# A change to a kernel

A Trainium2 kernel in raw Bass. Each change is traced through the code before it is run; then its result is given, and at the end why.

## The inputs

The reference program's inputs, by name, type and shape:

~~~text
x: float32 [8, 56, 128]
ctx_1024: float32 [8, 1500, 128]
g_xattn: float32 [1]
g_ffn: float32 [1]
L0_xattn_w_q: float32 [128, 1024]
L0_xattn_w_k: float32 [128, 1024]
L0_xattn_w_v: float32 [128, 1024]
L0_xattn_w_o: float32 [1024, 128]
L0_ffn_router_w: float32 [128, 14]
L0_ffn_rms_w: float32 [14, 128]
L0_ffn_w1: float32 [14, 128, 256]
L0_ffn_w2: float32 [14, 256, 128]
L0_ffn_rms_w_s: float32 [2, 128]
L0_ffn_w1_s: float32 [2, 128, 256]
L0_ffn_w2_s: float32 [2, 256, 128]
~~~

## The kernel

This version passes the check below. Parts that the changes do not touch are left out, as marked.

~~~python
from contextlib import ExitStack
# ... lines 2 to 7 stand in the diff
AX = mybir.AxisListType
B, Q, D = 8, 56, 128
KEYS = 1500
HEADS, HEAD = 16, 64
INNER = HEADS * HEAD
ROUTED, SHARED, HIDDEN = 14, 2, 256
EXPERTS = ROUTED + SHARED
TOKENS = B * Q
P = 128
PAIRS = B // 2
ROWS = 2 * Q
SLOT = 64
BANK = 512
KC = 12
KP = KEYS // KC
# ... lines 23 to 26 left out
LN_EPS = 1e-5
RMS_EPS = 1.1920929e-07
# ... lines 29 to 33 left out
RING_JOBS = (
    ["wkT0", "wkT1", "wqT0", "wqT1", "ctxT"]
    + [f"A{g}" for g in range(GROUPS)]
    + [f"K{s}" for s in range(4)] + ["xnT"] + [f"K{s}" for s in range(4, HEADS)]
    + ["wvT0", "wvT1"] + [f"M{g}" for g in range(GROUPS)]
)
for _t in range(PAIRS):
# ... lines 41 to 46 stand in the diff
G_BATCH_STEPS = 1 + HEADS * G_HEAD_STEPS
ACT_JOBS = [j for n, j in enumerate(RING_JOBS) if j[0] in "PC" or (n % 2 == 0 and j != "xnT")]
DVE_JOBS = [j for j in RING_JOBS if j not in ACT_JOBS]
def build(nc, A, out):
    ctx = ExitStack()
    with ctx:
        def sb(name, shape, dt=FP32):
            return ctx.enter_context(nc.sbuf_tensor(name, shape, dt))
        def pb(name, shape, dt=FP32):
            return ctx.enter_context(nc.psum_tensor(name, shape, dt))
        def sem(name):
# ... lines 58 to 64 stand in the diff
        wvT = wkT
        A_T = sb("A_T", [P, HEADS, D])
        M = sb("M", [P, HEADS, D])
        x_rows = sb("x_rows", [ROWS, PAIRS, D])
        xn_rows = sb("xn_rows", [ROWS, PAIRS, D])
# ... lines 70 to 78 left out
        hidden = [hidden_slots[:, s, :, :] for s in range(2)]
        square_junk = hidden_slots[:, :, :, :].rearrange("p s c n -> p (s c n)")
        ident = sb("ident", [P, P])
# ... lines 82 to 86 left out
        ln_stats = sb("ln_stats", [ROWS, PAIRS, 6])
        ln_mv = sb("ln_mv", [ROWS, PAIRS, 2])
        ln_var = sb("ln_var", [ROWS, PAIRS])
        ln_rstd = sb("ln_rstd", [ROWS, PAIRS])
        minus_half = sb("minus_half", [ROWS, PAIRS])
        gate_col = sb("gate_col", [P, 2])
        tanh_col = sb("tanh_col", [P, 2])
# ... lines 94 to 97 left out
        guard_ok = sb("guard_ok", [1, 1], INT32)
        x1 = sb("x1", [ROWS, PAIRS, D])
        router_w = sb("router_w", [P, ROUTED])
        rms_rows = sb("rms_rows", [EXPERTS, D])
# ... lines 102 to 114 stand in the diff
        rank = sb("rank", [ROWS, PAIRS, ROUTED])
        hit = [sb(f"hit{i}", [ROWS, PAIRS, ROUTED]) for i in range(2)]
        tie = [sb(f"tie{i}", [ROWS, PAIRS, ROUTED]) for i in range(2)]
        pick = [sb(f"pick{i}", [ROWS, PAIRS, ROUTED]) for i in range(2)]
        rest = sb("rest", [ROWS, PAIRS, ROUTED])
# ... lines 120 to 124 left out
        top_sum = sb("top_sum", [ROWS, PAIRS])
        gate_den = sb("gate_den", [ROWS, PAIRS])
# ... lines 127 to 133 stand in the diff
        prob_space = probs[:, :, :, :].rearrange("p s h k -> p (s h k)")
        mix_space = mixT[:, :, :].rearrange("p h n -> p (h n)")
        g_ctx = lay(key_space, 0, KP, KC * D).rearrange("p (c d) -> p c d", c=KC)
# ... lines 137 to 148 left out
        g_attn_dram = nc.dram_tensor("g_attn_dram", [TOKENS, D], FP32, kind="Internal").ap()
        ring = pb("ring", [P, RING_BANKS, BANK])
# ... lines 151 to 156 stand in the diff
            ring_filled act_drained dve_drained vector_steps
# ... lines 158 to 166 stand in the diff
            g_stored g_loaded g_x1_ready""".split()
        S = {n: sem(n) for n in names}
        ctx_loaded = [sem(f"ctx_loaded{b}") for b in range(B)]
        def bank_of(job):
            return RING_JOBS.index(job) % RING_BANKS
        def evacuated(job):
            if job in ACT_JOBS:
                return S["act_drained"], ACT_JOBS.index(job) + 1
            return S["dve_drained"], DVE_JOBS.index(job) + 1
        def wait_bank_free(pe, job):
            n = RING_JOBS.index(job)
            if n >= RING_BANKS:
                pe.wait_ge(*evacuated(RING_JOBS[n - RING_BANKS]))
        def wait_filled(eng, job):
            eng.wait_ge(S["ring_filled"], RING_JOBS.index(job) + 1)
        def bank(job, cols=BANK, rows=P):
            return ring[0:rows, bank_of(job), 0:cols]
        def evacuation(job):
            kind = job.rstrip("0123456789.")
            if kind in ("wkT", "wqT", "wvT"):
                dst = {"wkT": wkT, "wqT": wqT, "wvT": wvT}[kind]
# ... lines 188 to 193 left out
            if kind in "AM":
                g = int(job[1:])
                dst = {"A": A_T, "M": M}[kind]
# ... lines 197 to 203 left out
            bb, half = int(job.split(".")[1]), int(job.split(".")[2])
            return (mixT[:, 8 * half:8 * half + 8, bb * Q:bb * Q + Q],
                    bank(job, 8 * Q).rearrange("p (h q) -> p h q", h=8))
        block = ctx.enter_context(nc.Block())
        @block.sync
# ... lines 209 to 217 stand in the diff
                    .then_inc(ctx_loaded[b], 16)
            sp.dma_start(w1[:, 0:SHARED, :], A["L0_ffn_w1_s"].rearrange("e p f -> p e f"))\
                .then_inc(S["w1_loaded"], 16)
            sp.dma_start(w2[:, 0:SHARED, :, :],
                         A["L0_ffn_w2_s"].rearrange("e (c p) n -> p e c n", p=P))\
                .then_inc(S["w2_loaded"], 16)
            sp.dma_start(w1[:, SHARED:EXPERTS, :], A["L0_ffn_w1"].rearrange("e p f -> p e f"))\
                .then_inc(S["w1_loaded"], 16)
            sp.dma_start(w2[:, SHARED:EXPERTS, :, :],
                         A["L0_ffn_w2"].rearrange("e (c p) n -> p e c n", p=P))\
                .then_inc(S["w2_loaded"], 16)
# ... lines 229 to 235 stand in the diff
            nc.gpsimd.memset(ident[:, :], 0.0).then_inc(S["ident_zero"], 1)
            nc.gpsimd.memset(minus_half[:, :], -0.5)
            pool.wait_ge(S["ident_zero"], 1)
            nc.gpsimd.affine_select(out=ident[:, :], in_=ident[:, :], compare_op=ALU.not_equal,
# ... lines 240 to 256 left out
            nc.gpsimd.affine_select(out=causal_all[:, :, :], in_=causal_all[:, :, :],
                                    compare_op=ALU.is_ge, fill=MASKED, base=0,
                                    pattern=[[-1, KC], [-KC, 5]], channel_multiplier=1)\
# ... lines 260 to 301 stand in the diff
                wait_bank_free(pe, job)
                for i in range(4):
                    c = 4 * n + i
                    last = nc.tensor.transpose(ring[:, bank_of(job), i * P:(i + 1) * P],
                                               src[:, c * P:(c + 1) * P], ident[:, :])
                last.then_inc(S["ring_filled"], 1)
# ... lines 308 to 318 left out
            last.then_inc(S["ring_filled"], 1)
            for g in range(GROUPS):
# ... lines 321 to 323 left out
                wait_bank_free(pe, f"A{g}")
# ... lines 325 to 330 left out
                last.then_inc(S["ring_filled"], 1)
            def project_keys(s):
                job = f"K{s}"
                if s % 4 == 0:
                    pe.wait_ge(*evacuated(f"A{s // 4}"))
# ... lines 336 to 338 left out
                nc.tensor.matmul(ring[:, bank_of(job), 0:B * Q], A_T[:, s, :], ctx_headT[:, :],
                                 start=True, stop=True).then_inc(S["ring_filled"], 1)
# ... lines 341 to 347 left out
            last.then_inc(S["ring_filled"], 1)
            for s in range(4, HEADS):
                project_keys(s)
            def scores(t):
# ... lines 352 to 355 left out
                for half in range(2):
                    if t == 0:
                        pe.wait_ge(*evacuated(f"K{8 * half + 7}"))
                        pe.wait_ge(*evacuated(f"K{8 * half + 6}"))
# ... lines 360 to 366 left out
            def transpose_probs(t):
                pe.wait_ge(S["probs_ready"], t + 1)
                for g in range(GROUPS):
# ... lines 370 to 374 left out
                    last.then_inc(S["ring_filled"], 1)
            def mix_context(t):
                for half in range(2):
                    pe.wait_ge(*evacuated(f"P{t}.{2 * half}"))
                    pe.wait_ge(*evacuated(f"P{t}.{2 * half + 1}"))
                    for bb in range(2):
                        job = f"C{t}.{bb}.{half}"
                        wait_bank_free(pe, job)
                        nc.tensor.matmul(ring[:, bank_of(job), 0:8 * Q], ctx_head[:, 2 * t + bb, :],
                                         probsT[:, 8 * half:8 * half + 8, bb * Q:(bb + 1) * Q],
                                         start=True, stop=True).then_inc(S["ring_filled"], 1)
            def attention_out(t):
# ... lines 387 to 389 left out
                else:
                    pe.wait_ge(S["x1_ready"], t)
# ... lines 392 to 399 left out
            pe.wait_ge(S["wv_loaded"], 16)
# ... lines 401 to 403 left out
            for g in range(GROUPS):
# ... lines 405 to 413 left out
                last.then_inc(S["ring_filled"], 1)
            pe.wait_ge(S["rms_loaded"], 32)
            nc.tensor.transpose(misc_ps[:, 0:EXPERTS], rms_rows[:, :], ident[0:EXPERTS, 0:EXPERTS])\
                .then_inc(S["rms_filled"], 1)
            for t in range(PAIRS):
                if t + 1 < PAIRS:
# ... lines 420 to 435 stand in the diff
                    for c in range(KC):
                        last = nc.tensor.transpose(ring[:, c // 4, (c % 4) * KP:(c % 4 + 1) * KP],
                                                   g_ctx[:, c, :], ident[0:KP, 0:KP])
                    last.then_inc(S["g_ctxT_filled"], 1)
                    with pe.Fori(0, HEADS) as h:
# ... lines 441 to 466 left out
                        pe.wait_ge(S["g_mix_ready"], n + 1)
                        nc.tensor.matmul(misc_ps[0:Q, 0:D], g_mixT[:, :],
# ... lines 469 to 510 stand in the diff
                for u in range(4):
                    e = i * 4 + (LOOP_FROM + u)
# ... lines 513 to 530 stand in the diff
                          A["x"].rearrange("b q d -> (b q) d").rearrange("(t p) d -> p t d", p=ROWS))\
                .then_inc(S["x_loaded"], 16)
# ... lines 533 to 546 stand in the diff
                        dst, src = evacuation(job)
                        wait_filled(act, job)
                        nc.scalar.activation(dst, src, ACT.Copy).then_inc(S["act_drained"], 1)
            def square_sum(n, column, src):
                if n:
                    act.wait_ge(S["squares_done"], n)
                rows, cols = src.shape[0], src.shape[1]
# ... lines 554 to 556 left out
            def context_squares(batches):
                for b in batches:
                    act.wait_ge(ctx_loaded[b], 16)
                    square_sum(GROUPS + b, GROUPS + b, ctx_all[:, b, :])
            def softmax_exp(t):
                act.wait_ge(S["shifted_ready"], t + 1)
                nc.scalar.activation(probs[:, t % 2, :, :], probs[:, t % 2, :, :], ACT.Exp)\
# ... lines 564 to 584 stand in the diff
                with act.Fori(0, B) as b:
                    act.wait_ge(S["g_ctxT_filled"], b + 1)
                    nc.scalar.activation(g_ctxT.rearrange("p (k n) -> p k n", k=3),
                                         ring[:, 0:3, 0:4 * KP], ACT.Copy)\
# ... lines 589 to 608 left out
                    act.dma_start(g_attn_dram[bass.ds(b * Q, Q), :], g_acc[:, :])\
                        .then_inc(S["g_stored"], 16)
                act.wait_ge(S["g_stored"], 16 * B)
# ... lines 612 to 619 stand in the diff
            def silu(slot):
                nc.scalar.activation(hidden[slot], ring[:, 2 * slot:2 * slot + 2, 0:TOKENS],
                                     ACT.Silu).then_inc(S["hidden_ready"], 1)
            for e in range(LOOP_FROM):
                act.wait_ge(S["hidden_filled"], e + 1)
                if e >= 2:
                    act.wait_ge(S["expert_done"], e - 1)
                silu(e % 2)
            with act.Fori(0, LOOP_STEPS) as i:
                for u in range(4):
                    e = i * 4 + (LOOP_FROM + u)
                    act.wait_ge(S["hidden_filled"], e + 1)
                    act.wait_ge(S["expert_done"], e - 1)
                    silu((LOOP_FROM + u) % 2)
            act.wait_ge(S["hidden_filled"], EXPERTS)
            act.wait_ge(S["expert_done"], EXPERTS - 2)
            silu((EXPERTS - 1) % 2)
        @block.vector
        def _(dve):
            steps = [0]
            def then_wait(instruction):
                steps[0] += 1
                instruction.then_inc(S["vector_steps"], 1)
                dve.wait_ge(S["vector_steps"], steps[0])
            def evacuate_own(jobs):
                for job in jobs:
                    if job in DVE_JOBS:
                        dst, src = evacuation(job)
                        wait_filled(dve, job)
                        nc.vector.tensor_copy(dst, src).then_inc(S["dve_drained"], 1)
            def moments(rows):
                for t in range(PAIRS):
                    last = nc.vector.bn_stats(ln_stats[:, t, :], rows[:, t, :])
                then_wait(last)
# ... lines 654 to 659 stand in the diff
                .then_inc(S["ln1_var_ready"], 1)
            cut = [RING_JOBS.index(j) for j in ("K0", "wvT0", "P0.0")]
            evacuate_own(RING_JOBS[:cut[0]])
# ... lines 663 to 670 left out
            def softmax_shift(t):
                p = probs[:, t % 2, :, :]
                if t >= 2:
                    dve.wait_ge(S["ring_filled"], RING_JOBS.index(f"P{t - 2}.{GROUPS - 1}") + 1)
                for half in range(2):
                    dve.wait_ge(S["scores_ready"], 2 * t + half + 1)
                    nc.vector.scalar_tensor_tensor(
# ... lines 678 to 680 left out
                        op0=ALU.mult, op1=ALU.add).then_inc(S["scores_read"], 1)
                dve.wait_ge(S["scores_read"], 2 * t + 2)
                then_wait(nc.vector.tensor_reduce(row_max[:, :], p, AX.X, ALU.max))
                nc.vector.tensor_tensor(p, p, row_max[:, :].unsqueeze(2).to_broadcast([P, HEADS, Q]),
                                        ALU.subtract).then_inc(S["shifted_ready"], 1)
            def softmax_normalise(t):
                p = probs[:, t % 2, :, :]
                dve.wait_ge(S["exp_ready"], t + 1)
                then_wait(nc.vector.tensor_reduce(row_sum[:, :], p, AX.X, ALU.add))
                then_wait(nc.vector.reciprocal(row_inv[:, :], row_sum[:, :]))
                nc.vector.tensor_tensor(p, p, row_inv[:, :].unsqueeze(2).to_broadcast([P, HEADS, Q]),
                                        ALU.mult).then_inc(S["probs_ready"], 1)
            def first_residual(t):
                dve.wait_ge(S["attn_done"], t + 1)
                nc.vector.scalar_tensor_tensor(out=x1[:, t, :], in0=attn_ps[0:ROWS, 0:D],
# ... lines 696 to 716 stand in the diff
                        AX.X, ALU.max))
                    then_wait(nc.vector.tensor_tensor(guard_prod[:, :], guard_pair[:, 0:1],
# ... lines 719 to 727 stand in the diff
                    nc.vector.tensor_copy(g_xnT[:, :], xnT[:, bass.ds(b, 1), 0:Q]
                                          .rearrange("p a q -> p (a q)"))
                    nc.vector.tensor_copy(g_ctx.rearrange("p c d -> p (c d)"),
                                          ctx_all[:, bass.ds(b, 1), :].rearrange("p a n -> p (a n)"))\
                        .then_inc(S["g_batch_ready"], 1)
                    with dve.Fori(0, HEADS) as h:
# ... lines 734 to 739 left out
                        nc.vector.tensor_scalar(g_prob.rearrange("p (k n) -> p k n", k=3),
                                                ring[0:Q, 0:3, 0:4 * KP], SCALE, MASKED,
                                                ALU.mult, ALU.add).then_inc(S["g_vector_steps"], 1)
                        dve.wait_ge(S["g_vector_steps"], done + 1)
                        for k in range(3):
                            src = ring[0:Q, k, 0:4 * KP].rearrange("p (c n) -> p c n", c=4)
                            dst = g_prob[:, k * 4 * KP:(k + 1) * 4 * KP]
# ... lines 747 to 765 left out
                for t in range(PAIRS):
                    last = nc.vector.scalar_tensor_tensor(
                        out=x1[:, t, :], in0=attn_all[:, t, :], scalar=tanh_col[0:ROWS, 0:1],
# ... lines 769 to 791 stand in the diff
                wide(ratio), ALU.mult))
            then_wait(nc.vector.tensor_reduce(logit_max[:, :], logits[:, :, :], AX.X, ALU.max))
            nc.vector.tensor_tensor(shifted[:, :, :], logits[:, :, :], wide(logit_max), ALU.subtract)\
                .then_inc(S["logits_ready"], 1)
            dve.wait_ge(S["router_exp_ready"], 1)
            dve.wait_ge(S["moe_consts_ready"], 1)
            nc.vector.tensor_reduce(exp_sum[:, :], expo[:, :, :], AX.X, ALU.add)
            for i, values in enumerate((expo, rest)):
                then_wait(nc.vector.tensor_reduce(top[i][:, :], values[:, :, :], AX.X, ALU.max))
                then_wait(nc.vector.tensor_tensor(hit[i][:, :, :], values[:, :, :], wide(top[i]),
                                                  ALU.is_ge))
                then_wait(nc.vector.tensor_tensor(tie[i][:, :, :], hit[i][:, :, :], rank[:, :, :],
                                                  ALU.mult))
                then_wait(nc.vector.tensor_reduce(best_rank[i][:, :], tie[i][:, :, :], AX.X, ALU.max))
                then_wait(nc.vector.tensor_tensor(pick[i][:, :, :], tie[i][:, :, :],
                                                  wide(best_rank[i]), ALU.is_equal))
                if i == 0:
                    then_wait(nc.vector.scalar_tensor_tensor(
                        out=rest[:, :, :], in0=pick[0][:, :, :], scalar=-2.0, in1=expo[:, :, :],
                        op0=ALU.mult, op1=ALU.add))
            then_wait(nc.vector.tensor_tensor(pick[0][:, :, :], pick[0][:, :, :], pick[1][:, :, :],
                                              ALU.add))
            then_wait(nc.vector.tensor_tensor(chosen[:, :, :], pick[0][:, :, :], expo[:, :, :],
                                              ALU.mult))
            then_wait(nc.vector.tensor_reduce(top_sum[:, :], chosen[:, :, :], AX.X, ALU.add))
            then_wait(nc.vector.scalar_tensor_tensor(out=gate_den[:, :], in0=exp_sum[:, :],
# ... lines 818 to 837 stand in the diff
                add_expert(e % 2, static_gate(e))
            with dve.Fori(0, LOOP_STEPS) as i:
                for u in range(4):
                    e = i * 4 + (LOOP_FROM + u)
                    dve.wait_ge(S["expert_done"], e + 1)
# ... lines 843 to 856 stand in the diff
        "L0_ffn_rms_w_s", "L0_ffn_w1_s", "L0_ffn_w2_s"]
def kernel(**inputs):
# ... lines 859 to 873 left out
~~~

## The check

Each version is built for the chip and then run in the instruction-level simulator with its race detector on. The run must end, and the outputs must be finite and agree with the reference within bounds. A version can fail by a data race, a semaphore race, a deadlock, NaN or inf, wrong values, a read of memory that it has not written, or a refusal by the build. The simulator fills memory that was never written with NaN and refuses most reads of bytes that still belong to an earlier tile.

## Change 1, to the kernel above

~~~diff
--- before.py
+++ after.py
@@ -2,6 +2,7 @@
 import concourse.bass as bass
 from concourse import mybir
 FP32 = mybir.dt.float32
+FP32R = mybir.dt.float32r
 INT32 = mybir.dt.int32
 ACT = mybir.ActivationFunctionType
 ALU = mybir.AluOpType
@@ -41,6 +42,8 @@
     RING_JOBS += [f"P{_t}.{g}" for g in range(GROUPS)]
     RING_JOBS += [f"C{_t}.{bb}.{half}" for half in range(2) for bb in range(2)]
 RING_BANKS = 4
+WARM_PRODUCTS = 8
+GUARD_AT = PAIRS - 2
 LOOP_FROM = 3
 LOOP_STEPS = (EXPERTS - LOOP_FROM - 1) // 4
 G_HEAD_STEPS = 4
@@ -58,7 +61,7 @@
             return ctx.enter_context(nc.semaphore(name))
         wq = sb("wq", [P, INNER])
         wk = sb("wk", [P, INNER])
-        wv = sb("wv", [P, INNER])
+        wv = wk
         wo = sb("wo", [P, CHUNKS, D])
         wqT = sb("wqT", [P, CHUNKS, D])
         wkT = sb("wkT", [P, CHUNKS, D])
@@ -102,13 +105,21 @@
         rms_cols = sb("rms_cols", [P, EXPERTS])
         w1 = sb("w1", [P, EXPERTS, HIDDEN])
         w2 = sb("w2", [P, EXPERTS, 2, D])
-        w1_scaled = [sb(f"w1_scaled{s}", [P, HIDDEN]) for s in range(2)]
-        pow_base = sb("pow_base", [ROWS, 3, PAIRS])
-        pow_exp = sb("pow_exp", [ROWS, 3, PAIRS])
-        pow_out = sb("pow_out", [ROWS, 3, PAIRS])
+        w1_full = sb("w1_full", [P, HIDDEN])
+        w1_hi = [sb(f"w1_hi{s}", [P, HIDDEN], FP32R) for s in range(2)]
+        w1_lo = [sb(f"w1_lo{s}", [P, HIDDEN], FP32R) for s in range(2)]
+        h_base = sb("h_base", [ROWS, PAIRS])
+        h_scale = sb("h_scale", [ROWS, PAIRS])
+        ln2_var = sb("ln2_var", [ROWS, PAIRS])
+        ln2_inv = sb("ln2_inv", [ROWS, PAIRS])
+        ratio_square = sb("ratio_square", [ROWS, PAIRS])
+        half = sb("half", [ROWS, PAIRS])
+        warm = sb("warm", [P, P])
         ratio = sb("ratio", [ROWS, PAIRS])
         h_rows = sb("h_rows", [ROWS, PAIRS, D])
         hT = sb("hT", [P, TOKENS])
+        hT_hi = sb("hT_hi", [P, TOKENS], FP32R)
+        hT_lo = sb("hT_lo", [P, TOKENS], FP32R)
         logits = sb("logits", [ROWS, PAIRS, ROUTED])
         shifted = sb("shifted", [ROWS, PAIRS, ROUTED])
         expo = sb("expo", [ROWS, PAIRS, ROUTED])
@@ -127,7 +138,6 @@
         gate_inv = sb("gate_inv", [ROWS, PAIRS])
         gates = sb("gates", [ROWS, EXPERTS, PAIRS])
         moe = sb("moe", [ROWS, PAIRS, D])
-        result = sb("result", [ROWS, PAIRS, D])
         def lay(space, at, rows, n):
             return space[0:rows, at:at + n]
         key_space = keyproj[:, :, :].rearrange("p h n -> p (h n)")
@@ -151,6 +161,11 @@
         score_ps = pb("score_ps", [P, 2, BANK])
         attn_ps = pb("attn_ps", [P, BANK])
         misc_ps = pb("misc_ps", [P, BANK])
+        first_tiles = (PAIRS - 1) * ROWS
+        h_parts = [(range(PAIRS - 1), slice(0, first_tiles), misc_ps),
+                   ([PAIRS - 1], slice(first_tiles, TOKENS), attn_ps)]
+        last_tiles = [bank_tile[0:ROWS, 0:D] for bank_tile in
+                      (score_ps[:, (EXPERTS - 1) % 2, :], misc_ps[:, :], attn_ps[:, :], ring[:, 0, :])]
         names = """wk_loaded wq_loaded wv_loaded wo_loaded x_loaded ctx_head_loaded gates_loaded
             router_loaded rms_loaded w1_loaded w2_loaded
             ident_zero ident_ready causal_zero causal_slots causal_ready slots_zero moe_consts_ready
@@ -158,9 +173,10 @@
             ln1_var_ready ln1_rstd_ready xn_ready tanh_ready
             scores_ready scores_read shifted_ready exp_ready probs_ready attn_done x1_ready
             squares_done guard_max_ready guard_rows_ready guard_ready
-            pow_base_ready pow_ready h_ready hT_filled hT_ready rms_filled rms_ready
+            warm_ready table_loaded h_base_ready h_scale_ready g_h_scale_ready g_h_ready g_moment_steps ratio_square_ready
+            ratio_ready h_ready hT_filled hT_ready hT_full_ready hT_hi_ready rms_filled rms_ready
             logits_filled logits_ready router_exp_ready
-            w1_scaled_ready hidden_filled hidden_ready expert_done acc_done result_ready stored
+            w1_full_ready w1_hi_ready w1_scaled_ready hidden_filled hidden_ready expert_done acc_done last_tile_done result_ready stored
             g_batch_ready g_ctxT_filled g_ctxT_ready g_A_ready
             g_key_filled g_key_ready g_score_filled g_max_ready g_exp_ready g_prob_ready
             g_probT_filled g_probT_ready g_mix_filled g_mix_ready g_out_filled g_vector_steps
@@ -209,9 +225,18 @@
         def _(sp):
             sp.dma_start(wk[:, :], A["L0_xattn_w_k"]).then_inc(S["wk_loaded"], 16)
             sp.dma_start(wq[:, :], A["L0_xattn_w_q"]).then_inc(S["wq_loaded"], 16)
-            sp.dma_start(wv[:, :], A["L0_xattn_w_v"]).then_inc(S["wv_loaded"], 16)
             sp.dma_start(wo[:, :, :], A["L0_xattn_w_o"].rearrange("(c p) n -> p c n", p=P))\
                 .then_inc(S["wo_loaded"], 16)
+            sp.wait_ge(S["ring_filled"], RING_JOBS.index("wkT1") + 1)
+            sp.dma_start(wv[:, :], A["L0_xattn_w_v"]).then_inc(S["wv_loaded"], 16)
+            sp.dma_start(gate_col[:, 0:1], A["g_xattn"].partition_broadcast(P))\
+                .then_inc(S["gates_loaded"], 16)
+            sp.dma_start(gate_col[:, 1:2], A["g_ffn"].partition_broadcast(P))\
+                .then_inc(S["gates_loaded"], 16)
+            sp.dma_start(rms_rows[0:SHARED, :], A["L0_ffn_rms_w_s"]).then_inc(S["rms_loaded"], 16)
+            sp.dma_start(rms_rows[SHARED:EXPERTS, :], A["L0_ffn_rms_w"])\
+                .then_inc(S["rms_loaded"], 16)
+            sp.dma_start(router_w[:, :], A["L0_ffn_router_w"]).then_inc(S["router_loaded"], 16)
             for b in range(B):
                 sp.dma_start(ctx_all[:, b, :],
                              A["ctx_1024"][b, :, :].rearrange("(p c) d -> p (c d)", c=KC))\
@@ -229,7 +254,7 @@
             out_rows = out.rearrange("b q d -> (b q) d").rearrange("(t p) d -> p t d", p=ROWS)
             for t in range(PAIRS):
                 sp.wait_ge(S["result_ready"], t + 1)
-                sp.dma_start(out_rows[:, t, :], result[:, t, :]).then_inc(S["stored"], 16)
+                sp.dma_start(out_rows[:, t, :], moe[:, t, :]).then_inc(S["stored"], 16)
             sp.wait_ge(S["stored"], 16 * PAIRS)
         @block.gpsimd
         def _(pool):
@@ -260,42 +285,55 @@
                 .then_inc(S["causal_ready"], 1)
             nc.gpsimd.iota(rank[:, :, :], pattern=[[0, PAIRS], [-1, ROUTED]], base=ROUTED,
                            channel_multiplier=0, allow_small_or_imprecise_dtypes=True)
-            nc.gpsimd.memset(pow_exp[:, 0, :], -0.5)
-            nc.gpsimd.memset(pow_exp[:, 1, :], 0.5)
-            nc.gpsimd.memset(pow_exp[:, 2, :], -0.5)
-            nc.gpsimd.memset(gates[:, 0:SHARED, :], 1.0).then_inc(S["moe_consts_ready"], 1)
-            def scale_w1(e, slot):
-                nc.gpsimd.tensor_scalar(w1_scaled[slot][:, :], w1[:, e, :], rms_col(e), None,
-                                        ALU.mult).then_inc(S["w1_scaled_ready"], 1)
-            def rms_col(e):
-                return rms_cols[:, bass.ds(e, 1)]
-            def scale_w1(e):
-                nc.gpsimd.tensor_tensor(w1_scaled[e % 2][:, :], w1[:, e, :],
-                                        rms_cols[:, e:e + 1].to_broadcast([P, HIDDEN]),
-                                        ALU.mult).then_inc(S["w1_scaled_ready"], 1)
+            nc.gpsimd.memset(half[:, :], 0.5).then_inc(S["moe_consts_ready"], 1)
+            def scale_w1(slot, e, weights, factors):
+                scale = factors.to_broadcast([P, HIDDEN])
+                nc.gpsimd.tensor_tensor(w1_full[:, :], weights, scale, ALU.mult)\
+                    .then_inc(S["w1_full_ready"], 1)
+                nc.gpsimd.tensor_tensor(w1_hi[slot][:, :], weights, scale, ALU.mult)\
+                    .then_inc(S["w1_hi_ready"], 1)
+                pool.wait_ge(S["w1_hi_ready"], e + 1)
+                pool.wait_ge(S["w1_full_ready"], e + 1)
+                nc.gpsimd.tensor_tensor(w1_lo[slot][:, :], w1_full[:, :],
+                                        w1_hi[slot][:, :].bitcast(FP32), ALU.subtract)\
+                    .then_inc(S["w1_scaled_ready"], 1)
+            def scale_w1_static(e):
+                if e:
+                    pool.wait_ge(S["w1_scaled_ready"], e)
+                scale_w1(e % 2, e, w1[:, e, :], rms_cols[:, e:e + 1])
             pool.wait_ge(S["rms_ready"], 1)
             pool.wait_ge(S["w1_loaded"], 32)
             for e in range(2):
-                scale_w1(e)
-            pool.wait_ge(S["pow_base_ready"], 1)
+                scale_w1_static(e)
             pool.wait_ge(S["moe_consts_ready"], 1)
-            nc.gpsimd.tensor_tensor(pow_out[:, :, :], pow_base[:, :, :], pow_exp[:, :, :], ALU.pow)\
-                .then_inc(S["pow_ready"], 1)
+            for t in range(PAIRS):
+                pool.wait_ge(S["h_base_ready"], t + 1)
+                nc.gpsimd.tensor_tensor(h_scale[:, t:t + 1], h_base[:, t:t + 1],
+                                        minus_half[:, 0:1], ALU.pow)\
+                    .then_inc(S["h_scale_ready"], 1)
+            nc.gpsimd.tensor_tensor(h_scale[:, 0:PAIRS - 1], h_base[:, 0:PAIRS - 1],
+                                    minus_half[:, 0:PAIRS - 1], ALU.pow)\
+                .then_inc(S["g_h_scale_ready"], 1)
+            pool.wait_ge(S["ratio_square_ready"], 1)
+            nc.gpsimd.tensor_tensor(ratio[:, :], ratio_square[:, :], half[:, :], ALU.pow)\
+                .then_inc(S["ratio_ready"], 1)
             pool.wait_ge(S["hidden_filled"], 1)
-            scale_w1(2)
+            scale_w1_static(2)
             with pool.Fori(0, LOOP_STEPS) as i:
                 for u in range(4):
                     e = i * 4 + (LOOP_FROM + u)
                     pool.wait_ge(S["hidden_filled"], e - 1)
-                    nc.gpsimd.tensor_tensor(
-                        w1_scaled[(LOOP_FROM + u) % 2][:, :],
-                        w1[:, bass.ds(e, 1), :].rearrange("p a f -> p (a f)"),
-                        rms_cols[:, bass.ds(e, 1)].to_broadcast([P, HIDDEN]), ALU.mult)\
-                        .then_inc(S["w1_scaled_ready"], 1)
+                    pool.wait_ge(S["w1_scaled_ready"], e)
+                    scale_w1((LOOP_FROM + u) % 2, e,
+                             w1[:, bass.ds(e, 1), :].rearrange("p a f -> p (a f)"),
+                             rms_cols[:, bass.ds(e, 1)])
             pool.wait_ge(S["hidden_filled"], EXPERTS - 2)
-            scale_w1(EXPERTS - 1)
+            scale_w1_static(EXPERTS - 1)
         @block.tensor
         def _(pe):
+            pe.wait_ge(S["warm_ready"], 1)
+            for _n in range(WARM_PRODUCTS):
+                nc.tensor.matmul(misc_ps[:, 0:P], warm[:, :], warm[:, :], start=True, stop=True)
             pe.wait_ge(S["ident_ready"], 1)
             def transpose_weights(name, src, n):
                 job = f"{name}{n}"
@@ -420,16 +458,17 @@
                     scores(t + 1)
                 transpose_probs(t)
                 mix_context(t)
-                if t == PAIRS - 1:
+                if t == GUARD_AT:
                     pe.wait_ge(S["guard_max_ready"], 1)
                     pe.wait_ge(S["rms_ready"], 1)
                     for k in range(2):
                         last = nc.tensor.transpose(misc_ps[0:1, k * P:(k + 1) * P],
                                                    guard_max[:, k:k + 1], ident[:, :])
                     last.then_inc(S["guard_rows_ready"], 1)
+                if t == PAIRS - 1:
+                    pe.wait_ge(S["guard_ready"], 1)
+                    ok = pe.value_load(guard_ok[0:1, 0:1], min_val=0, max_val=1)
                 attention_out(t)
-            pe.wait_ge(S["guard_ready"], 1)
-            ok = pe.value_load(guard_ok[0:1, 0:1], min_val=0, max_val=1)
             with pe.If(ok < 1):
                 with pe.Fori(0, B) as b:
                     pe.wait_ge(S["g_batch_ready"], b + 1)
@@ -469,42 +508,57 @@
                                          M[:, bass.ds(h, 1), :].rearrange("p a d -> p (a d)"),
                                          start=True, stop=True).then_inc(S["g_out_filled"], 1)
                 pe.wait_ge(S["g_vector_steps"], B * G_BATCH_STEPS)
-            pe.wait_ge(S["h_ready"], 1)
-            for t in range(PAIRS):
-                last = nc.tensor.transpose(attn_ps[:, t * ROWS:(t + 1) * ROWS], h_rows[:, t, :],
-                                           ident[0:ROWS, 0:ROWS])
-            last.then_inc(S["hT_filled"], 1)
-            pe.wait_ge(S["hT_ready"], 1)
-            pe.wait_ge(S["router_loaded"], 16)
-            for t in range(PAIRS):
-                last = nc.tensor.matmul(misc_ps[0:ROWS, t * ROUTED:(t + 1) * ROUTED],
-                                        hT[:, t * ROWS:(t + 1) * ROWS], router_w[:, :],
-                                        start=True, stop=True)
-            last.then_inc(S["logits_filled"], 1)
-            def hidden_products(slot):
+                pe.wait_ge(S["g_h_ready"], 1)
+            def transpose_rows(part):
+                tiles, cols, sums = h_parts[part]
+                pe.wait_ge(S["h_ready"], tiles[-1] + 1)
+                for t in tiles:
+                    last = nc.tensor.transpose(sums[:, t * ROWS:(t + 1) * ROWS], h_rows[:, t, :],
+                                               ident[0:ROWS, 0:ROWS])
+                last.then_inc(S["hT_filled"], 1)
+            def router_logits():
+                pe.wait_ge(S["router_loaded"], 16)
+                pe.wait_ge(S["hT_full_ready"], 2)
+                for t in range(PAIRS):
+                    last = nc.tensor.matmul(misc_ps[0:ROWS, t * ROUTED:(t + 1) * ROUTED],
+                                            hT[:, t * ROWS:(t + 1) * ROWS], router_w[:, :],
+                                            start=True, stop=True)
+                last.then_inc(S["logits_filled"], 1)
+            def hidden_products(slot, cols=slice(0, TOKENS)):
                 for c in range(2):
-                    last = nc.tensor.matmul(ring[:, 2 * slot + c, 0:TOKENS],
-                                            w1_scaled[slot][:, c * P:(c + 1) * P], hT[:, :],
-                                            start=True, stop=True)
-                last.then_inc(S["hidden_filled"], 1)
+                    hi, lo = (w[slot][:, c * P:(c + 1) * P] for w in (w1_hi, w1_lo))
+                    sums = ring[:, 2 * slot + c, cols]
+                    nc.tensor.matmul(sums, hi, hT_hi[:, cols], start=True, stop=False)
+                    nc.tensor.matmul(sums, hi, hT_lo[:, cols], start=False, stop=False)
+                    last = nc.tensor.matmul(sums, lo, hT_hi[:, cols], start=False, stop=True)
+                return last
+            def output_tile(dst, slot, t, w2_chunk):
+                for c in range(2):
+                    last = nc.tensor.matmul(dst, hidden[slot][:, c, t * ROWS:(t + 1) * ROWS],
+                                            w2_chunk(c), start=(c == 0), stop=(c == 1))
+                return last
             def expert_output(slot, w2_chunk):
                 for t in range(PAIRS):
-                    for c in range(2):
-                        last = nc.tensor.matmul(score_ps[0:ROWS, slot, t * D:(t + 1) * D],
-                                                hidden[slot][:, c, t * ROWS:(t + 1) * ROWS],
-                                                w2_chunk(c), start=(c == 0), stop=(c == 1))
+                    last = output_tile(score_ps[0:ROWS, slot, t * D:(t + 1) * D], slot, t, w2_chunk)
                 last.then_inc(S["expert_done"], 1)
             def static_w2(e):
                 return lambda c: w2[:, e, c, :]
-            pe.wait_ge(S["w1_scaled_ready"], 1)
-            hidden_products(0)
-            pe.wait_ge(S["w1_scaled_ready"], 2)
-            hidden_products(1)
+            transpose_rows(0)
+            for e in range(2):
+                pe.wait_ge(S["w1_scaled_ready"], e + 1)
+                pe.wait_ge(S["hT_ready"], 1)
+                hidden_products(e, h_parts[0][1])
+            pe.wait_ge(S["x1_ready"], PAIRS)
+            transpose_rows(1)
+            pe.wait_ge(S["hT_ready"], 2)
+            for e in range(2):
+                hidden_products(e, h_parts[1][1]).then_inc(S["hidden_filled"], 1)
+            router_logits()
             pe.wait_ge(S["w2_loaded"], 32)
             pe.wait_ge(S["hidden_ready"], 1)
             expert_output(0, static_w2(0))
             pe.wait_ge(S["w1_scaled_ready"], 3)
-            hidden_products(0)
+            hidden_products(0).then_inc(S["hidden_filled"], 1)
             pe.wait_ge(S["hidden_ready"], 2)
             expert_output(1, static_w2(1))
             with pe.Fori(0, LOOP_STEPS) as i:
@@ -513,18 +567,22 @@
                     slot = (LOOP_FROM + u) % 2
                     pe.wait_ge(S["w1_scaled_ready"], e + 1)
                     pe.wait_ge(S["hidden_ready"], e - 1)
-                    hidden_products(slot)
+                    hidden_products(slot).then_inc(S["hidden_filled"], 1)
                     pe.wait_ge(S["hidden_ready"], e)
                     pe.wait_ge(S["acc_done"], e - 2)
                     expert_output(1 - slot, lambda c: w2[:, bass.ds(e - 1, 1), c, :]
                                   .rearrange("p a n -> p (a n)"))
             pe.wait_ge(S["w1_scaled_ready"], EXPERTS)
             pe.wait_ge(S["hidden_ready"], EXPERTS - 2)
-            hidden_products((EXPERTS - 1) % 2)
-            for e in range(EXPERTS - 2, EXPERTS):
-                pe.wait_ge(S["hidden_ready"], e + 1)
-                pe.wait_ge(S["acc_done"], e - 1)
-                expert_output(e % 2, static_w2(e))
+            hidden_products((EXPERTS - 1) % 2).then_inc(S["hidden_filled"], 1)
+            pe.wait_ge(S["hidden_ready"], EXPERTS - 1)
+            pe.wait_ge(S["acc_done"], EXPERTS - 3)
+            expert_output((EXPERTS - 2) % 2, static_w2(EXPERTS - 2))
+            pe.wait_ge(S["hidden_ready"], EXPERTS)
+            pe.wait_ge(S["acc_done"], EXPERTS - 2)
+            for t in range(PAIRS):
+                output_tile(last_tiles[t], (EXPERTS - 1) % 2, t, static_w2(EXPERTS - 1))\
+                    .then_inc(S["last_tile_done"], 1)
         @block.scalar
         def _(act):
             act.dma_start(x_rows[:, :, :],
@@ -533,14 +591,9 @@
             act.dma_start(ctx_head[:, :, :],
                           A["ctx_1024"][:, 0:Q, :].rearrange("b k d -> k b d"))\
                 .then_inc(S["ctx_head_loaded"], 16)
-            act.dma_start(gate_col[:, 0:1], A["g_xattn"].partition_broadcast(P))\
-                .then_inc(S["gates_loaded"], 16)
-            act.dma_start(gate_col[:, 1:2], A["g_ffn"].partition_broadcast(P))\
-                .then_inc(S["gates_loaded"], 16)
-            act.dma_start(rms_rows[0:SHARED, :], A["L0_ffn_rms_w_s"]).then_inc(S["rms_loaded"], 16)
-            act.dma_start(rms_rows[SHARED:EXPERTS, :], A["L0_ffn_rms_w"])\
-                .then_inc(S["rms_loaded"], 16)
-            act.dma_start(router_w[:, :], A["L0_ffn_router_w"]).then_inc(S["router_loaded"], 16)
+            act.wait_ge(S["warm_ready"], 1)
+            nc.scalar.activation(tanh_col[0:1, 0:1], warm[0:1, 0:1], ACT.Exp)\
+                .then_inc(S["table_loaded"], 1)
             def evacuate_own(jobs):
                 for job in jobs:
                     if job in ACT_JOBS:
@@ -564,21 +617,23 @@
                     .then_inc(S["exp_ready"], 1)
             cut = [RING_JOBS.index(j) for j in ("K8", "wvT0", "P0.0")]
             evacuate_own(RING_JOBS[:cut[0]])
-            act.wait_ge(S["gates_loaded"], 32)
-            nc.scalar.activation(tanh_col[:, :], gate_col[:, :], ACT.Tanh).then_inc(S["tanh_ready"], 1)
             act.wait_ge(S["causal_zero"], 1)
             for g in range(GROUPS):
                 act.wait_ge(*evacuated(f"A{g}"))
                 square_sum(g, g, A_T[:, 4 * g:4 * g + 4, :].rearrange("p h d -> p (h d)"))
             evacuate_own(RING_JOBS[cut[0]:cut[1]])
             evacuate_own(RING_JOBS[cut[1]:cut[2]])
+            context_squares(range(0, 1))
+            act.wait_ge(S["gates_loaded"], 32)
+            act.wait_ge(S["table_loaded"], 1)
+            nc.scalar.activation(tanh_col[:, :], gate_col[:, :], ACT.Tanh).then_inc(S["tanh_ready"], 1)
             softmax_exp(0)
             for t in range(PAIRS):
                 evacuate_own([f"P{t}.{g}" for g in range(GROUPS)])
                 if t + 1 < PAIRS:
                     softmax_exp(t + 1)
                 evacuate_own([f"C{t}.{bb}.{half}" for half in range(2) for bb in range(2)])
-                context_squares([range(0, 3), range(3, 6), range(6, 8), []][t])
+                context_squares([range(1, 4), range(4, 8), [], []][t])
             act.wait_ge(S["guard_ready"], 1)
             ok = act.value_load(guard_ok[0:1, 0:1], min_val=0, max_val=1)
             with act.If(ok < 1):
@@ -612,8 +667,14 @@
                 act.dma_start(attn_all[:, :, :], g_attn_dram.rearrange("(t p) d -> p t d", p=ROWS))\
                     .then_inc(S["g_loaded"], 16)
                 act.wait_ge(S["g_loaded"], 16)
-            act.wait_ge(S["hT_filled"], 1)
-            nc.scalar.activation(hT[:, :], attn_ps[:, 0:TOKENS], ACT.Copy).then_inc(S["hT_ready"], 1)
+            for part, (_tiles, cols, sums) in enumerate(h_parts):
+                act.wait_ge(S["hT_filled"], part + 1)
+                nc.scalar.activation(hT_hi[:, cols], sums[:, cols], ACT.Copy)\
+                    .then_inc(S["hT_hi_ready"], 1)
+            for part, (_tiles, cols, sums) in enumerate(h_parts):
+                act.wait_ge(S["hT_ready"], part + 1)
+                nc.scalar.activation(hT[:, cols], sums[:, cols], ACT.Copy)\
+                    .then_inc(S["hT_full_ready"], 1)
             act.wait_ge(S["logits_ready"], 1)
             nc.scalar.activation(expo[:, :, :], shifted[:, :, :], ACT.Exp)\
                 .then_inc(S["router_exp_ready"], 1)
@@ -654,6 +715,7 @@
                 for t in range(PAIRS):
                     last = nc.vector.bn_aggr(ln_mv[:, t, :], ln_stats[:, t, :])
                 then_wait(last)
+            nc.vector.memset(warm[:, :], 0.0).then_inc(S["warm_ready"], 1)
             dve.wait_ge(S["x_loaded"], 16)
             moments(x_rows)
             nc.vector.tensor_scalar(ln_var[:, :], ln_mv[:, :, 1], LN_EPS, None, ALU.add)\
@@ -696,21 +758,40 @@
                                                scalar=tanh_col[0:ROWS, 0:1], in1=x_rows[:, t, :],
                                                op0=ALU.mult, op1=ALU.add)\
                     .then_inc(S["x1_ready"], 1)
+            def second_moments(tiles, after_step=then_wait):
+                for t in tiles:
+                    last = nc.vector.bn_stats(ln_stats[:, t, :], x1[:, t, :])
+                after_step(last)
+                for t in tiles:
+                    last = nc.vector.bn_aggr(ln_mv[:, t, :], ln_stats[:, t, :])
+                after_step(last)
+                cols = slice(tiles[0], tiles[-1] + 1)
+                return nc.vector.tensor_scalar(h_base[:, cols], ln_mv[:, cols, 1],
+                                               1.0 + RMS_EPS, LN_EPS * RMS_EPS, ALU.mult, ALU.add)
+            def normalised(t):
+                return nc.vector.tensor_scalar(h_rows[:, t, :], x1[:, t, :], ln_mv[:, t, 0:1],
+                                               h_scale[:, t:t + 1], ALU.subtract, ALU.mult)
             softmax_shift(0)
             evacuate_own(RING_JOBS[cut[1]:cut[2]])
             softmax_normalise(0)
             dve.wait_ge(S["rms_filled"], 1)
             nc.vector.tensor_copy(rms_cols[:, :], misc_ps[:, 0:EXPERTS]).then_inc(S["rms_ready"], 1)
             dve.wait_ge(S["tanh_ready"], 1)
+            nc.vector.tensor_copy(gates[:, 0:SHARED, :], tanh_col[0:ROWS, 1:2].unsqueeze(2)
+                                  .to_broadcast([ROWS, SHARED, PAIRS]))
             for t in range(PAIRS):
                 if t + 1 < PAIRS:
                     softmax_shift(t + 1)
                     softmax_normalise(t + 1)
-                else:
+                if t == GUARD_AT:
                     dve.wait_ge(S["squares_done"], GROUPS + B)
                     nc.vector.tensor_reduce(guard_max[:, 0:1], guard_parts[:, 0:GROUPS], AX.X, ALU.max)
                     nc.vector.tensor_reduce(guard_max[:, 1:2], guard_parts[:, GROUPS:GROUPS + B],
                                             AX.X, ALU.max).then_inc(S["guard_max_ready"], 1)
+                if t >= 1:
+                    dve.wait_ge(S["h_scale_ready"], t)
+                    normalised(t - 1).then_inc(S["h_ready"], 1)
+                if t == GUARD_AT:
                     dve.wait_ge(S["guard_rows_ready"], 1)
                     then_wait(nc.vector.tensor_reduce(
                         guard_pair[:, :], misc_ps[0:1, 0:2 * P].rearrange("p (k n) -> p k n", k=2),
@@ -719,9 +800,13 @@
                                                       guard_pair[:, 1:2], ALU.mult))
                     nc.vector.tensor_scalar(guard_ok[:, :], guard_prod[:, :], GUARD_LIMIT, None,
                                             ALU.is_lt).then_inc(S["guard_ready"], 1)
+                if t == PAIRS - 1:
+                    dve.wait_ge(S["guard_ready"], 1)
+                    ok = dve.value_load(guard_ok[0:1, 0:1], min_val=0, max_val=1)
                 first_residual(t)
-            dve.wait_ge(S["guard_ready"], 1)
-            ok = dve.value_load(guard_ok[0:1, 0:1], min_val=0, max_val=1)
+                if t < PAIRS - 1:
+                    dve.wait_ge(S["x1_ready"], t + 1)
+                    second_moments([t]).then_inc(S["h_base_ready"], 1)
             with dve.If(ok < 1):
                 with dve.Fori(0, B) as b:
                     nc.vector.memset(g_acc[:, :], 0.0).then_inc(S["g_vector_steps"], 1)
@@ -769,23 +854,36 @@
                         in1=x_rows[:, t, :], op0=ALU.mult, op1=ALU.add)
                 last.then_inc(S["g_x1_ready"], 1)
                 dve.wait_ge(S["g_x1_ready"], 1)
+                g_steps = [0]
+                def g_then_wait(instruction):
+                    g_steps[0] += 1
+                    instruction.then_inc(S["g_moment_steps"], 1)
+                    dve.wait_ge(S["g_moment_steps"], g_steps[0])
+                second_moments(range(PAIRS - 1), g_then_wait)
+            def subtract_hi(part):
+                _tiles, cols, sums = h_parts[part]
+                dve.wait_ge(S["hT_hi_ready"], part + 1)
+                nc.vector.tensor_tensor(hT_lo[:, cols], sums[:, cols], hT_hi[:, cols].bitcast(FP32),
+                                        ALU.subtract).then_inc(S["hT_ready"], 1)
             dve.wait_ge(S["x1_ready"], PAIRS)
-            moments(x1)
-            nc.vector.tensor_scalar(pow_base[:, 0:2, :],
-                                    ln_mv[:, :, 1].unsqueeze(1).to_broadcast([ROWS, 2, PAIRS]),
-                                    1.0 + RMS_EPS, LN_EPS * RMS_EPS, ALU.mult, ALU.add)
-            nc.vector.tensor_scalar(pow_base[:, 2, :], ln_mv[:, :, 1], LN_EPS, None, ALU.add)\
-                .then_inc(S["pow_base_ready"], 1)
-            dve.wait_ge(S["pow_ready"], 1)
-            for t in range(PAIRS):
-                last = nc.vector.tensor_scalar(h_rows[:, t, :], x1[:, t, :], ln_mv[:, t, 0:1],
-                                               pow_out[:, 0, t:t + 1], ALU.subtract, ALU.mult)
-            last.then_inc(S["h_ready"], 1)
-            then_wait(nc.vector.tensor_tensor(ratio[:, :], pow_out[:, 1, :], pow_out[:, 2, :],
-                                              ALU.mult))
+            second_moments([PAIRS - 1]).then_inc(S["h_base_ready"], 1)
+            with dve.If(ok < 1):
+                dve.wait_ge(S["g_h_scale_ready"], 1)
+                for t in range(PAIRS - 1):
+                    last = normalised(t)
+                last.then_inc(S["g_h_ready"], 1)
+            subtract_hi(0)
+            dve.wait_ge(S["h_scale_ready"], PAIRS)
+            normalised(PAIRS - 1).then_inc(S["h_ready"], 1)
+            then_wait(nc.vector.tensor_scalar(ln2_var[:, :], ln_mv[:, :, 1], LN_EPS, None, ALU.add))
+            then_wait(nc.vector.reciprocal(ln2_inv[:, :], ln2_var[:, :]))
+            nc.vector.tensor_tensor(ratio_square[:, :], h_base[:, :], ln2_inv[:, :], ALU.mult)\
+                .then_inc(S["ratio_square_ready"], 1)
+            subtract_hi(1)
             def wide(col):
                 return col[:, :].unsqueeze(2).to_broadcast([ROWS, PAIRS, ROUTED])
             dve.wait_ge(S["logits_filled"], 1)
+            dve.wait_ge(S["ratio_ready"], 1)
             then_wait(nc.vector.tensor_tensor(
                 logits[:, :, :],
                 misc_ps[0:ROWS, 0:PAIRS * ROUTED].rearrange("p (t e) -> p t e", t=PAIRS),
@@ -818,20 +916,21 @@
                                                      scalar=GATE_EPS, in1=top_sum[:, :],
                                                      op0=ALU.mult, op1=ALU.add))
             then_wait(nc.vector.reciprocal(gate_inv[:, :], gate_den[:, :]))
+            then_wait(nc.vector.tensor_scalar(gate_inv[:, :], gate_inv[:, :],
+                                              tanh_col[0:ROWS, 1:2], None, ALU.mult))
             then_wait(nc.vector.tensor_tensor(
                 gates[:, SHARED:EXPERTS, :].rearrange("p e t -> p t e"), chosen[:, :, :],
                 wide(gate_inv), ALU.mult))
-            def add_expert(slot, gate):
+            def add_expert(slot, gate, before=moe):
                 for t in range(PAIRS):
                     last = nc.vector.scalar_tensor_tensor(
                         out=moe[:, t, :], in0=score_ps[0:ROWS, slot, t * D:(t + 1) * D],
-                        scalar=gate(t), in1=moe[:, t, :], op0=ALU.mult, op1=ALU.add)
+                        scalar=gate(t), in1=before[:, t, :], op0=ALU.mult, op1=ALU.add)
                 last.then_inc(S["acc_done"], 1)
             def static_gate(e):
                 return lambda t: gates[:, e, t:t + 1]
             dve.wait_ge(S["expert_done"], 1)
-            nc.vector.tensor_copy(moe[:, :, :].rearrange("p t d -> p (t d)"), score_ps[0:ROWS, 0, :])\
-                .then_inc(S["acc_done"], 1)
+            add_expert(0, static_gate(0), before=x1)
             for e in range(1, LOOP_FROM):
                 dve.wait_ge(S["expert_done"], e + 1)
                 dve.wait_ge(S["acc_done"], e)
@@ -843,14 +942,13 @@
                     dve.wait_ge(S["acc_done"], e)
                     add_expert((LOOP_FROM + u) % 2, lambda t: gates[:, bass.ds(e, 1), t]
                                .rearrange("p a -> p a"))
-            dve.wait_ge(S["expert_done"], EXPERTS)
             dve.wait_ge(S["acc_done"], EXPERTS - 1)
-            add_expert((EXPERTS - 1) % 2, static_gate(EXPERTS - 1))
-            dve.wait_ge(S["acc_done"], EXPERTS)
+            e = EXPERTS - 1
             for t in range(PAIRS):
-                nc.vector.scalar_tensor_tensor(out=result[:, t, :], in0=moe[:, t, :],
-                                               scalar=tanh_col[0:ROWS, 1:2], in1=x1[:, t, :],
-                                               op0=ALU.mult, op1=ALU.add)\
+                dve.wait_ge(S["last_tile_done"], t + 1)
+                nc.vector.scalar_tensor_tensor(
+                    out=moe[:, t, :], in0=last_tiles[t],
+                    scalar=gates[:, e, t:t + 1], in1=moe[:, t, :], op0=ALU.mult, op1=ALU.add)\
                     .then_inc(S["result_ready"], 1)
 _INS = ["x", "ctx_1024", "g_xattn", "g_ffn", "L0_xattn_w_q", "L0_xattn_w_k", "L0_xattn_w_v",
         "L0_xattn_w_o", "L0_ffn_router_w", "L0_ffn_rms_w", "L0_ffn_w1", "L0_ffn_w2",
~~~

### Trace

1. The diff, in order.
 - New constants: FP32R, WARM_PRODUCTS 8, GUARD_AT 2.
 - `wv = wk`. `w1_scaled`, the `pow_*` tiles and `result` go. `w1_full/hi/lo`, `h_base`, `h_scale`, `half`, `warm`, `hT_hi`, `hT_lo` come, with `h_parts` over misc_ps and attn_ps, `last_tiles` over four banks, and new semaphores.
 - SP: wv is loaded after a wait, small loads move here, and the output leaves from `moe`.
 - Pool: hi/lo split, per-tile `h_scale`, `ratio`.
 - PE: warm products, guard at t=2, split transposes, three-product hidden, last expert by tile.
 - ACT: early Exp, tanh later, squares redistributed, `hT_hi` then `hT`.
 - DVE: moments inside the loop, second `If`, tanh folded into the gates, final tiles.

2. Does the wv load overwrite wk too soon? SP waits `ring_filled` at index 1 + 1 = 2, after both wkT transposes. Only those transposes are printed as reading wk's raw weights, and the wvT transposes wait `wv_loaded`. ACT waits 32 on gates and PE 32 on rms, each the sum of two DMAs. Safe.

3. Warm tile: DVE memsets it; PE and ACT wait `warm_ready`. The products write misc_ps, which only PE has touched so far; the rms transpose follows on PE, where matmuls complete in order. ACT's write to `tanh_col[0:1,0:1]` precedes the full tanh through `table_loaded`.

4. Can moving the guard to t=2 deadlock? `squares_done` 12 needs 4 group squares, then batch 0 before the loop, 1..3 at t=0 and 4..7 at t=1. The sums wait for 4, 5, ..., 11 in that order. DVE at t=2 first runs shift and normalise 3, which need ACT's exp 3; ACT reaches it after evacuating P2, and PE filled P2 from `probs_ready` 3, posted in DVE's t=1. PE then reaches the guard transposes and DVE reduces them. PE's following `attention_out(2)` needs x1_ready 2, already given. At t=3 PE waits `guard_ready`, so later misc_ps writes follow the DVE read. No cycle appears.

5. Tile moments. At t=0 DVE waits x1_ready 1, takes stats and aggregate with `then_wait` after each, and posts h_base_ready 1. Pool writes h_scale column 0. DVE t=1 waits h_scale_ready 1 and normalises tile 0; t=3 waits 3 and normalises tile 2, making h_ready 3. Pool gets past `rms_ready` because DVE posts it before this loop.

6. Does Pool's unconditional rewrite of `h_scale[:, 0:3]` race with those reads? It follows h_base_ready 4, posted by DVE after x1_ready 4, hence after `normalised(2)`. The later DVE read in the ordinary path is column 3, guarded by h_scale_ready 4, and the rewrite covers only columns 0..2. The Trainium skill warns that consecutive Pool instructions do not order the Q7 cores across partitions; here both writes use the same partitions, and DVE waited for the first three before allowing the rewrite. No race.

7. Fallback branch: DVE rewrites x1, waits `g_x1_ready`, then runs moments for tiles 0..2, reaching g_moment_steps 1 and 2. After h_base_ready 4 its second `If` waits `g_h_scale_ready`, rewrites h_rows 0..2 and posts `g_h_ready`. PE waits on that inside its own branch before any transpose of h_rows. Pool needs nothing from PE there, so the chain ends.

8. Split transposes: part 0 is cols 0:336 in misc_ps, part 1 is 336:448 in attn_ps. PE waits x1_ready 4 before part 1, so `first_residual(3)` has finished with attn_ps. ACT writes hT_hi part 0; DVE subtracts after hT_hi_ready 1; PE multiplies after hT_ready 1. ACT's full copy of part 0 waits hT_ready 1 and part 1 waits hT_ready 2, so ACT and DVE do not read one bank together. Router logits write misc_ps only after hT_full_ready 2. The subtraction has one PSUM input and one SBUF input, which is legal.

9. Does progress survive the interleaving? DVE subtracts part 0, waits h_scale_ready 4 from Pool, posts h_ready 4, then ratio_square, then waits hT_hi_ready 2. PE's first products need only w1_scaled_ready 1 and 2, posted before Pool's h_scale loop. Pool computes ratio before its `hidden_filled` wait. All of these advance.

10. Could the second column range damage the first in ring banks 0..3? Its `start=True` clears bits across the bank. The Trainium skill's PSUM page says bits are cleared and data kept, and each first-range three-product group is already complete. The second range accumulates only over 336:448. `hidden_filled` is posted only after it, so ACT cannot read early.

11. Weight split: e=0 posts full and hi 1, and lo waits both. e=1 waits w1_scaled_ready 1 before overwriting w1_full. e=2 waits hidden_filled 1, freeing slot 0. In the Fori e runs 3..14: at e=7, hidden_filled 6 means product 5 is done with slot 1, and w1_scaled_ready 7 frees w1_full. e=15 waits 14 and 15. Both matmul operands are FP32R tiles written in that type; the subtraction reads the hi tile bitcast.

12. Values: ratio was h_base^0.5 times (var+eps)^-0.5; it is now (h_base/(var+eps))^0.5, the same. Shared gates are tanh, routed gates carry tanh through gate_inv, and accumulation starts from x1, so the final residual is included. The copy source [112,1,1] broadcasts to [112,2,4]. `half` is a tile; the printed loops named `half` sit in nested functions or comprehensions. Its memset posts moe_consts_ready, which Pool waits for.

13. Last expert: PE waits hidden_ready 16 and acc_done 14. Score bank 1 held expert 13, already added. misc_ps was last read for logits and attn_ps for hT, both ordered earlier. Ring bank 0 held e=14, read by silu before hidden_ready 15. Four last_tile_done values 1..4 match DVE's waits; acc_done 15 precedes the in-place moe writes, and each DMA waits result_ready t+1.

14. Space: additions are 1024 + 2048 + 2048 + 512 + 3584 bytes plus small tiles; removals are 4096 + 2048 + 2048 plus small ones. Growth is about 1 KiB, and the total is not printed.

15. No fault is established. The riskiest new access is Pool's rewrite of h_scale columns 0..2, closed by `pool.wait_ge(S["h_base_ready"], t + 1)` at t=3. A pass is forecast, with some doubt left for unprinted space and builder rules.

Verdict before the run: it passes the check (chance of passing: 84 in 100).

### Result

The version passed the check.

## Why change 1 passed

A near version failed with a data race:

~~~text
PsumBankConflict: PSUM bank conflict (core 0): DVE READ(attn_ps) and the earlier Activation READ(attn_ps) both use PSUM bank 6, partitions 0-31, and nothing orders them: the earlier instruction is Activation instruction #70 and engine DVE is only synchronized with Activation instructions through #69.
Prior Instruction I-1160 : ACT Activation out=[dt.float32@hT_set:[[448, 128], [1, 448]]] in=[dt.float32@attn_ps_set:[[512, 128], [1, 448]], 0, 1, 0] func=ActivationFunctionType.Copy  update:S[hT_full_ready]++1
[cut]
~~~

From that version to this one (the hunks that bear on the fault; 3 others are left out):

~~~diff
--- before.py
+++ after.py
@@ -162,4 +162,9 @@
         attn_ps = pb("attn_ps", [P, BANK])
         misc_ps = pb("misc_ps", [P, BANK])
+        first_tiles = (PAIRS - 1) * ROWS
+        h_parts = [(range(PAIRS - 1), slice(0, first_tiles), misc_ps),
+                   ([PAIRS - 1], slice(first_tiles, TOKENS), attn_ps)]
+        last_tiles = [bank_tile[0:ROWS, 0:D] for bank_tile in
+                      (score_ps[:, (EXPERTS - 1) % 2, :], misc_ps[:, :], attn_ps[:, :], ring[:, 0, :])]
         names = """wk_loaded wq_loaded wv_loaded wo_loaded x_loaded ctx_head_loaded gates_loaded
             router_loaded rms_loaded w1_loaded w2_loaded
@@ -566,9 +575,13 @@
             pe.wait_ge(S["w1_scaled_ready"], EXPERTS)
             pe.wait_ge(S["hidden_ready"], EXPERTS - 2)
-            hidden_products((EXPERTS - 1) % 2)
-            for e in range(EXPERTS - 2, EXPERTS):
-                pe.wait_ge(S["hidden_ready"], e + 1)
-                pe.wait_ge(S["acc_done"], e - 1)
-                expert_output(e % 2, static_w2(e), S["last_tile_done"] if e == EXPERTS - 1 else None)
+            hidden_products((EXPERTS - 1) % 2).then_inc(S["hidden_filled"], 1)
+            pe.wait_ge(S["hidden_ready"], EXPERTS - 1)
+            pe.wait_ge(S["acc_done"], EXPERTS - 3)
+            expert_output((EXPERTS - 2) % 2, static_w2(EXPERTS - 2))
+            pe.wait_ge(S["hidden_ready"], EXPERTS)
+            pe.wait_ge(S["acc_done"], EXPERTS - 2)
+            for t in range(PAIRS):
+                output_tile(last_tiles[t], (EXPERTS - 1) % 2, t, static_w2(EXPERTS - 1))\
+                    .then_inc(S["last_tile_done"], 1)
         @block.scalar
         def _(act):
@@ -655,9 +668,12 @@
                     .then_inc(S["g_loaded"], 16)
                 act.wait_ge(S["g_loaded"], 16)
-            act.wait_ge(S["hT_filled"], 1)
-            nc.scalar.activation(hT_hi[:, :], attn_ps[:, 0:TOKENS], ACT.Copy)\
-                .then_inc(S["hT_hi_ready"], 1)
-            nc.scalar.activation(hT[:, :], attn_ps[:, 0:TOKENS], ACT.Copy)\
-                .then_inc(S["hT_full_ready"], 1)
+            for part, (_tiles, cols, sums) in enumerate(h_parts):
+                act.wait_ge(S["hT_filled"], part + 1)
+                nc.scalar.activation(hT_hi[:, cols], sums[:, cols], ACT.Copy)\
+                    .then_inc(S["hT_hi_ready"], 1)
+            for part, (_tiles, cols, sums) in enumerate(h_parts):
+                act.wait_ge(S["hT_ready"], part + 1)
+                nc.scalar.activation(hT[:, cols], sums[:, cols], ACT.Copy)\
+                    .then_inc(S["hT_full_ready"], 1)
             act.wait_ge(S["logits_ready"], 1)
             nc.scalar.activation(expo[:, :, :], shifted[:, :, :], ACT.Exp)\
@@ -845,4 +861,9 @@
                     dve.wait_ge(S["g_moment_steps"], g_steps[0])
                 second_moments(range(PAIRS - 1), g_then_wait)
+            def subtract_hi(part):
+                _tiles, cols, sums = h_parts[part]
+                dve.wait_ge(S["hT_hi_ready"], part + 1)
+                nc.vector.tensor_tensor(hT_lo[:, cols], sums[:, cols], hT_hi[:, cols].bitcast(FP32),
+                                        ALU.subtract).then_inc(S["hT_ready"], 1)
             dve.wait_ge(S["x1_ready"], PAIRS)
             second_moments([PAIRS - 1]).then_inc(S["h_base_ready"], 1)
@@ -852,4 +873,5 @@
                     last = normalised(t)
                 last.then_inc(S["g_h_ready"], 1)
+            subtract_hi(0)
             dve.wait_ge(S["h_scale_ready"], PAIRS)
             normalised(PAIRS - 1).then_inc(S["h_ready"], 1)
@@ -858,7 +880,5 @@
             nc.vector.tensor_tensor(ratio_square[:, :], h_base[:, :], ln2_inv[:, :], ALU.mult)\
                 .then_inc(S["ratio_square_ready"], 1)
-            dve.wait_ge(S["hT_hi_ready"], 1)
-            nc.vector.tensor_tensor(hT_lo[:, :], attn_ps[:, 0:TOKENS], hT_hi[:, :].bitcast(FP32),
-                                    ALU.subtract).then_inc(S["hT_ready"], 1)
+            subtract_hi(1)
             def wide(col):
                 return col[:, :].unsqueeze(2).to_broadcast([ROWS, PAIRS, ROUTED])
@@ -928,5 +948,5 @@
                 dve.wait_ge(S["last_tile_done"], t + 1)
                 nc.vector.scalar_tensor_tensor(
-                    out=moe[:, t, :], in0=score_ps[0:ROWS, e % 2, t * D:(t + 1) * D],
+                    out=moe[:, t, :], in0=last_tiles[t],
                     scalar=gates[:, e, t:t + 1], in1=moe[:, t, :], op0=ALU.mult, op1=ALU.add)\
                     .then_inc(S["result_ready"], 1)
~~~

The most fragile place is the split of `hT`, where ACT and DVE both read the transposed sums. ACT writes `hT_hi` and posts `hT_hi_ready`. DVE then runs `subtract_hi`, and ACT later makes the full copy of the same sums.

The near version issued that full copy directly after the `hT_hi` copy, while DVE waited only for `hT_hi_ready`. Its message names the two reads: Activation #70, the copy to `hT` from attn_ps, and a DVE read of attn_ps in bank 6. DVE was synchronized only through #69, which by the printed order is the `hT_hi` copy. Two reads are enough: the message calls it a conflict, and the Trainium skill's PSUM page counts ScalarE read against VectorE read on one bank and quadrant as a collision.

Here `act.wait_ge(S["hT_ready"], part + 1)` stands before each full copy, and `hT_ready` is posted by the subtraction itself. While ACT copies part 0 from misc_ps, DVE can only be reading attn_ps for part 1. ACT's full copy of part 1 from attn_ps waits for `hT_ready` 2. The kernel before the change had one ACT copy of attn_ps here and no DVE subtraction, so no such pair existed.

The near version also read its last tiles from one score bank while PE could still fill later tiles there. That is likely a second conflict, not run; `last_tiles` uses four banks.

On a chip. No chip run of this version is shown, and a pass in the simulator leaves that open.

The trace in hindsight. The forecast was right. Step 8 decided it: the full copy of part 0 waits for `hT_ready` 1 and that of part 1 for 2, "so ACT and DVE do not read one bank together". That is the pair in the near version's message. Step 13 lists the four separate destinations of the last expert and their waits, though not what a shared bank would risk. Step 9 is inexact: it says PE's first products need only w1_scaled_ready 1 and 2, but they also wait for `hT_ready` 1, as step 8 says; its conclusion stands. Step 14 rested on an unprinted space total, and step 2 on the printed readers of wk alone; the pass settles both for the build and simulator. Its last step named the rewrite of `h_scale` as the riskiest access; that one is ordered as step 6 says, but the `hT` split was the place that failed nearby.

To carry over. When a change makes a second engine read a PSUM bank that another engine still copies from, order the two reads by a semaphore posted by the first reader, since two reads of one bank and quadrant also collide.
